# A change to a kernel

A Trainium2 kernel in raw Bass. Each change is traced through the code before it is run; then its result is given, and at the end why.

## The inputs

From the reference program:

~~~python
kernel_name = 'mk_decoder_preln_d1_seqx_r8_6d1da4'
~~~

The reference program's inputs, by name, type and shape:

~~~text
x: float32 [4, 512, 128]
ctx_1024: float32 [4, 77, 128]
mask_BxS2_ik0: int32 [4, 77]
L0_attn_Wq: float32 [128, 128]
L0_attn_bq: float32 [128]
L0_attn_Wk: float32 [128, 128]
L0_attn_bk: float32 [128]
L0_attn_Wv: float32 [128, 128]
L0_attn_bv: float32 [128]
L0_attn_Wo: float32 [128, 128]
L0_attn_bo: float32 [128]
L0_xattn_Wq: float32 [128, 128]
L0_xattn_bq: float32 [128]
L0_xattn_Wk: float32 [128, 128]
L0_xattn_bk: float32 [128]
L0_xattn_Wv: float32 [128, 128]
L0_xattn_bv: float32 [128]
L0_ffn_gate_weight: float32 [8, 128]
L0_ffn_w_gate: float32 [8, 64, 128]
L0_ffn_w_up: float32 [8, 64, 128]
L0_ffn_w_down: float32 [8, 128, 64]
L0_ffn_ws_gate: float32 [128, 128]
L0_ffn_ws_up: float32 [128, 128]
L0_ffn_ws_down: float32 [128, 128]
~~~

## The kernel

This version passes the check below. Parts that the changes do not touch are left out, as marked.

~~~python
import struct
from contextlib import ExitStack
import concourse.bass as bass
from concourse import mybir
ALU = mybir.AluOpType
ACT = mybir.ActivationFunctionType
AX_X = mybir.AxisListType.X
F32 = mybir.dt.float32
BF16 = mybir.dt.bfloat16
I32 = mybir.dt.int32
U32 = mybir.dt.uint32
P = 128
B = 4
N = 512
NT = N // P
H = 16
DK = P // H
NK = 77
E = 8
FC = 5
NPART = 3
QK = NPART * NPART * DK
ROWX = 96
KM = 96
KS = ROWX + NPART
KMX = ROWX + NPART
KSX = ROWX + 2 * NPART
SCALE = float(DK) ** -0.5
EPS = 1e-5
ROUTE = 2.5
TWO_ONES = struct.unpack("f", struct.pack("I", 0x3F803F80))[0]
START = 1
FAR = -1e30
MAX_TILES = [(qt, g, k) for qt, k in enumerate((4, 2, 1, 1)) for g in range(0, 4, k)]
NM = len(MAX_TILES)
XMAX_TILES = [(qt, h, n) for qt in range(NT) for h, n in ((0, 6), (6, 5), (11, 5))]
PIECES = ([[(g, 0, 0)] for g in range(4)]
          + [[(g, 1, 0), (g, 3, 384)] for g in range(4)]
          + [[(0, 2, 0), (1, 2, 256)], [(2, 2, 0), (3, 2, 256)]])
SETS = [(0, 4), (4, 8), (8, 10)]
GROUPS = [(half, e) for half in range(2) for e in range(2)]
SLOTS = 3 * len(GROUPS)
STEPS = 4
HEAD = SLOTS // 3
X_MAX = {(5, 0): (0, 1), (5, 1): (2, 3), (5, 2): (4, 5), (6, 0): (6, 7), (6, 1): (8, 9), (6, 2): (10, 11)}
X_SCORES = {(7, 2): (0,), (7, 3): (1,), (8, 0): (2, 3), (8, 1): (4, 5), (8, 2): (6, 7), (8, 3): (8, 9),
            (9, 0): (10,), (9, 1): (11,), (9, 2): (12,), (9, 3): (13,), (10, 0): (14,), (10, 1): (15,)}
X_VALUES = {(8, 2): 0, (9, 0): 1, (9, 3): 2, (10, 3): 3}
TPG = len(PIECES)
TILES = TPG * len(GROUPS)
POOL_TILES = (0, 3, 5, 8)
def heads(half, e):
    return slice(8 * half + e, 8 * half + 8, 2)
def head(half, e, g):
    return 8 * half + 2 * g + e
def on_pool(t):
    return t % TPG in POOL_TILES
def set_tiles(s):
    return range(TPG * (s // 3) + SETS[s % 3][0], TPG * (s // 3) + SETS[s % 3][1])
def applied_before(t, pool):
    return sum(on_pool(x) == pool for x in range(t + 1))
def kind_of(t):
    return 0 if t % TPG < 4 else 1 if t % TPG < 8 else 2
def first(b):
    return isinstance(b, int) and b == 0
BANK_USES = (4 + 4 * (NM + 1)) // 2
def front_uses(b):
    return 0 if first(b) else BANK_USES * b - 6
def max_uses(b, grp, last=False):
    if grp == 0:
        return BANK_USES * b + 2
    return BANK_USES * b + 8 + 6 * (grp - 1) + (2 if grp == 3 and not last else 0)
C_USES = 36
CT, KV, AT, OUT_PROJ, XNT, XQ, XMAX, XSCORE = 1, 2, 4, 5, 6, 7, 8, 20
HALF = (0, 3)
BETWEEN = (4, 6, 6, 6, 7)
def pairs_before(b, u):
    return 0 if first(b) else sum(n <= u for n in BETWEEN)
def c_uses(b, u):
    return (0 if first(b) else (C_USES // 2 + FC) * b - FC) + u // 2 + pairs_before(b, u)
def c_written(b, u):
    return (0 if first(b) else (C_USES + 2 * FC) * b - 2 * FC) + u + 2 * pairs_before(b, u) + 1
def between(b, c):
    return 0 if isinstance(b, int) and b == B - 1 else BETWEEN[c]
def e_uses(b, c, k):
    return (C_USES // 2 + FC) * (b + 1) - FC + (between(b, c) + 1 - k) // 2 + c
def e_written(b, c, k):
    return (C_USES + 2 * FC) * (b + 1) - 2 * FC + between(b, c) + 2 * c + k + 1
def s_tiles(i, j):
    tiles = set_tiles(i)
    return tiles[j:j + 1] if i % 3 < 2 else tiles if j == 0 else ()
GROUP_3 = {(5, 3): (0, 1), (6, 0): (2, 3), (6, 1): (4, 5), (6, 2): (6,), (6, 3): (7,),
           (7, 0): (8,), (7, 1): (9,), (7, 2): (10,)}
AHEAD = 4
def maxima(i, j):
    if 5 <= i < 8:
        return GROUP_3.get((i, j), ())
    if i % 3 < 2:
        n = AHEAD + 4 * (i % 3) + j
        return (n,) if n < NM else ()
    return (j,)
def max_group(s, i):
    grp = i // 3 + 1 + (i % 3 == 2)
    return s + grp // 4, grp % 4
def max_stage(i, last):
    return not (last and i >= SLOTS - 4)
def batches(engine, slot):
    def body(b, last=False):
        for i in range(HEAD, SLOTS):
            slot(i, s=b, c=None if first(b) else b - 1, last=last)
        for i in range(HEAD):
            slot(i, s=None if last else b + 1, c=b, e=None if first(b) else b - 1)
    for i in range(HEAD):
        slot(i, s=0)
# ... lines 115 to 122 left out
POOL_N, DVE_N = applied_before(TILES - 1, True), applied_before(TILES - 1, False)
def decoder_layer(nc, x, ctx_in, mask, w, bias_cols, bias_rows, wgu, wd, gate, squares, decay, sel, iota,
# ... lines 125 to 128 left out
    with ctx:
        def sb(name, shape, dt=F32):
            return ctx.enter_context(nc.sbuf_tensor(name, shape, dt))
        def sem(name):
            s = ctx.enter_context(nc.semaphore(name))
            counted.append(s)
            return s
        counted = []
        q_scr = nc.dram_tensor("q_scr", (NPART, P, N), BF16, kind="Internal").ap()
        k_scr = nc.dram_tensor("k_scr", (2 * NPART - 1, P, N), BF16, kind="Internal").ap()
        qx_scr = nc.dram_tensor("qx_scr", (NPART, P, N), BF16, kind="Internal").ap()
        mask_scr = nc.dram_tensor("mask_scr", (NPART, B, P), BF16, kind="Internal").ap()
        mx_scr = nc.dram_tensor("mx_scr", (NPART * 4, N), BF16, kind="Internal").ap()
        mxx_scr = nc.dram_tensor("mxx_scr", (NPART * H, N), BF16, kind="Internal").ap()
        kx_scr = nc.dram_tensor("kx_scr", (2 * NPART - 1, P, NK), BF16, kind="Internal").ap()
        w_sb = sb("w_sb", [P, 7, P])
        WQ, WK, WV, WO, WXQ, WXK, WXV = range(7)
# ... lines 146 to 188 left out
        at = sb("at", [P, NT, P])
# ... lines 190 to 232 left out
        ga = sb("ga", [P, N])
        hm = sb("hm", [P, FC, N])
        yo = sb("yo", [P, NT, P])
        bank = [ctx.enter_context(nc.psum_tensor(f"bank{i}", [P, N], F32)) for i in range(8)]
# ... lines 237 to 276 left out
        c_free = [sem("c_free0"), sem("c_free1")]
# ... lines 278 to 290 left out
        tanh_done = sem("tanh_done")
# ... lines 292 to 297 left out
            def _(sp):
                for s in counted:
                    sp.sem_inc(s, START)
        N_FIRST, N_W = 4, 8
        block = ctx.enter_context(nc.Block())
        @block.sync
        def _(sp):
# ... lines 305 to 319 left out
            def stack_rows(scr):
                return scr.rearrange("i (d h) t -> (i d) h t", h=H)
            def parts_out(b):
                sp.wait_ge(s_split, START + 6 * b + 6)
                sp.dma_start(q_scr.rearrange("i r t -> r i t"), q_part[:, :, :]).then_inc(scr_out, 16)
                sp.dma_start(k_scr[0:NPART].rearrange("i r t -> r i t"), k_part[:, :, :]).then_inc(scr_out, 16)
                sp.dma_start(k_scr[NPART:].rearrange("i r t -> r i t"), k_part[:, 0:NPART - 1, :])\
                  .then_inc(scr_out, 16)
# ... lines 328 to 337 left out
            def s_max_rows(b, grp, last):
                sp.wait_ge(mb_free[1], START + max_uses(b, grp, last) + NM // 2 + 1)
                sp.dma_start(mx_scr, mxT[:, :]).then_inc(max_row, 16)
                sp.wait_ge(max_row, START + 128 * b + 32 * grp + 16)
                sp.dma_start(Qs[ROWX:ROWX + NPART, heads(*GROUPS[grp]), :],
                             mx_scr.rearrange("(i h) t -> i h t", h=4)).then_inc(max_row, 16)
            def load_ctx(b):
                if not first(b):
                    sp.wait_ge(c_ready, START + c_written(b - 1, XMAX))
                sp.dma_start(cin[:, :], ctx_in[b]).then_inc(ctx_in_s, 16)
            def mask_row(b):
                sp.wait_ge(xpv_done, START + 4 * b)
                for i in reversed(range(NPART)):
                    sp.dma_start(Kx[ROWX + i:ROWX + i + 1, :, :],
                                 mask_scr[i:i + 1, bass.ds(b, 1), :].broadcast_to([1, H, P]))\
                      .then_inc(mask_rows, 16)
# ... lines 354 to 363 left out
            def x_queries(b):
                sp.wait_ge(x_split, START + 6 * b + 6)
                sp.dma_start(qx_scr.rearrange("i r t -> r i t"), qx_part[:, :, :]).then_inc(xscr_out, 16)
                sp.wait_ge(xscr_out, START + 48 * b + 48)
                for s in range(NPART):
                    row = DK * NPART * s
                    sp.dma_start(Qx[row:row + DK * NPART, :, :], stack_rows(qx_scr)).then_inc(xq_in, 16)
            def store_y(b):
                sp.wait_ge(y_ready, START + b + 1)
                sp.dma_start(out_v[b], yo[:, :, :]).then_inc(y_out, 16)
# ... lines 374 to 406 left out
        def _(pool):
            pool.memset(eps_sb[:, :], EPS)
            pool.memset(half_pow[:, :], -0.5).then_inc(preset, 1)
            def zero_rows(stack):
                return pool.memset(stack[0:ROWX, :, :].bitcast(F32), 0.0)
            def s_norm_step(b):
                pool.wait_ge(s_ln, START + 3 * b + 2)
                pool.tensor_tensor(ve[:, :], mv[:, :, 1], eps_sb[:, :], ALU.add).then_inc(s_rstd, 1)
                pool.wait_ge(s_rstd, START + 2 * b + 1)
                pool.tensor_tensor(rstd[:, :], ve[:, :], half_pow[:, :], ALU.pow).then_inc(s_rstd, 1)
            def s_bias(b):
                if not first(b):
                    pool.wait_ge(c_free[OUT_PROJ % 2], START + c_uses(b - 1, OUT_PROJ) + 1)
                pool.wait_ge(x_in, START + 16 * b + 16)
                pool.tensor_tensor(xb[:, :, :], xin[:, :, :], brow[:, 1:2, :].broadcast_to([P, NT, P]),
                                   ALU.add).then_inc(xb_done, 1)
            def s_values_in(b):
                pool.wait_ge(mb_free[1], START + front_uses(b) + 2)
                pool.wait_ge(pv_done, START + 12 * b)
                for e in range(2):
                    for t in range(NT):
                        v = v_sb[:, t].rearrange("p (g e d) -> p g e d", e=2, d=DK)[:, :, e, :]
                        bv = brow[:, 0].rearrange("p (g e d) -> p g e d", e=2, d=DK)[:, :, e, :]
                        last = pool.tensor_tensor(Vs[:, t, e:H:2, DK * e:DK * e + DK], v, bv, ALU.add)
                last.then_inc(v_in, 1)
            def x_norm_step(b, k):
                pool.wait_ge(x_ln, START + 6 * b + 3 * k + 2)
                pool.tensor_tensor(vex[:, :], mvx[:, :, 1], eps_sb[:, :], ALU.add).then_inc(x_rstd, 1)
                pool.wait_ge(x_rstd, START + 4 * b + 2 * k + 1)
                pool.tensor_tensor(rstdx[:, :], vex[:, :], half_pow[:, :], ALU.pow).then_inc(x_rstd, 1)
            def decay_tiles(b, s):
                for t in set_tiles(s):
                    if on_pool(t):
                        pool.wait_ge(exp_done, START + TILES * b + t + 1)
                        pool.tensor_tensor(Ps[:, t % TPG, :], Ps[:, t % TPG, :], dec[:, kind_of(t), :],
                                           ALU.mult).then_inc(dec_pool, 1)
# ... lines 443 to 481 left out
        def _(act):
            def copy(dst, src, signal):
                act.activation(dst, src, ACT.Copy).then_inc(signal, 1)
            def load_x(b):
                act.wait_ge(xb_done, START + b)
                act.wait_ge(s_ln, START + 3 * b)
                act.dma_start(xin[:, :, :], x_v[b]).then_inc(x_in, 16)
            def s_front(b):
                act.wait_ge(s_tr, START + b + 1)
                act.wait_ge(s_proj, START + 3 * b)
                copy(xnT[:, :], mx_bank[0][:, :], mb_free[0])
            def s_queries_keys(b):
                for i, part in ((0, q_part), (1, k_part)):
                    act.wait_ge(s_proj, START + 3 * b + 1 + i)
                    act.wait_ge(scr_out, START + 48 * b)
                    act.wait_ge(s_split, START + 6 * b)
                    ps = mx_bank[1 - i]
                    act.activation(qk_f[:, i, :], ps[:, :], ACT.Identity, bias=bcol[:, i:i + 1])
                    act.activation(part[:, 0, :], ps[:, :], ACT.Identity, bias=bcol[:, i:i + 1])\
                       .then_inc(mb_free[1 - i], 1)
            def s_max_row(b, grp):
                act.wait_ge(mx_tr, START + 4 * b + grp + 1)
                act.wait_ge(max_row, START + 128 * b + 32 * grp)
                copy(mxT[:, :], mx_bank[1][0:NPART * 4, 0:N // 2].bitcast(BF16), mb_free[1])
            def s_exp(b, i, t):
                act.wait_ge(sc_ready, START + TILES * b + t + 1)
                act.wait_ge(pv_done, START + (max(i - 2, 0) if first(b) else SLOTS * b + i - 2))
                act.activation(Ps[:, t % TPG, :], sc_bank[t % 2][:, :], ACT.Exp, scale=SCALE)\
                   .then_inc(exp_done, 1)
            def s_out(b, half):
                act.wait_ge(pv_done, START + SLOTS * b + 6 * half + 6)
                if not first(b):
                    act.wait_ge(c_ready, START + c_written(b - 1, XMAX))
                copy(Nh[:, half, :], s_bank[:, :], sb_free)
            def s_at(b):
                act.wait_ge(c_ready, START + c_written(b, AT))
                copy(atT[:, :], c_bank[AT % 2][:, :], c_free[AT % 2])
            def c_context(b):
                act.wait_ge(c_ready, START + c_written(b, CT))
                copy(cT[:, :], c_bank[CT % 2][:, 0:NK], c_free[CT % 2])
            def c_keys(b):
                act.wait_ge(c_ready, START + c_written(b, KV))
                act.wait_ge(xscr_out, START + 48 * b)
                act.activation(kx_f[:, :], c_bank[KV % 2][:, 0:NK], ACT.Identity, bias=bcol[:, 3:4])
                act.activation(kx_part[:, 0, :], c_bank[KV % 2][:, 0:NK], ACT.Identity, bias=bcol[:, 3:4])\
                   .then_inc(kx_ready, 1)
            def c_norm(b):
                act.wait_ge(c_ready, START + c_written(b, XNT))
                copy(xn2T[:, :], c_bank[XNT % 2][:, :], c_free[XNT % 2])
            def c_queries(b):
                act.wait_ge(c_ready, START + c_written(b, XQ))
                act.activation(qx_f[:, :], c_bank[XQ % 2][:, :], ACT.Identity, bias=bcol[:, 2:3])
                act.activation(qx_part[:, 0, :], c_bank[XQ % 2][:, :], ACT.Identity, bias=bcol[:, 2:3])\
                   .then_inc(c_free[XQ % 2], 1)
            def c_max_row(b):
                act.wait_ge(xb_ready, START + 10 * b + 1)
                act.wait_ge(xmax_row, START + 32 * b)
                copy(mxxT[:, :], x_bank[0:NPART * H, 0:N // 2].bitcast(BF16), xb_free)
                act.wait_ge(xb_free, START + 8 * b + 1)
                act.dma_start(mxx_scr, mxxT[:, :]).then_inc(xmax_row, 16)
            def c_max_stack(b):
                act.wait_ge(xmax_row, START + 32 * b + 16)
                act.dma_start(Qx[ROWX + NPART:ROWX + 2 * NPART, :, :], mxx_scr.rearrange("(i h) t -> i h t", h=H))\
                   .then_inc(xmax_row, 16)
            def c_exp(b, t):
                u = XSCORE + t
                act.wait_ge(c_ready, START + c_written(b, u))
                act.wait_ge(xpv_done, START + 4 * b + max(t // 4 - 1, 0))
                act.activation(Px[:, t % 8, :], c_bank[u % 2][:, :], ACT.Exp, scale=SCALE)\
                   .then_inc(c_free[u % 2], 1)
            def c_out(b, half):
                act.wait_ge(xpv_done, START + 4 * b + 2 * half + 2)
                copy(Nx[:, half, :], x_bank[:, :], xb_free)
            def experts_in(b):
                act.wait_ge(xb_ready, START + 10 * b + 4)
                copy(xeT[:, :], x_bank[:, :], xb_free)
            def logits(b):
                act.wait_ge(xb_ready, START + 10 * b + 5)
                act.activation(eg[:, :, :], x_bank[:, 0:NT * E].rearrange("p (t e) -> p t e", e=E),
                               ACT.Exp, scale=-1.0).then_inc(xb_free, 1)
            def expert(b, c):
                act.wait_ge(c_ready, START + e_written(b, c, 0))
                act.activation(th[:, :], c_bank[0][:, :], ACT.Tanh, scale=0.5).then_inc(tanh_done, 1)
            def weights(b):
                act.wait_ge(xb_ready, START + 10 * b + 6)
                copy(combT[0:NPART * E, :], x_bank[0:NPART * E, 0:N // 2].bitcast(BF16), xb_free)
            def slot(i, s=None, c=None, e=None, last=False):
                for j in range(STEPS):
                    at = (i, j)
                    if s is not None:
                        for t in s_tiles(i, j):
                            s_exp(s, i, t)
                        if i % 3 == 2 and j == 0 and not (last and i == 11):
                            s_max_row(s + (i == 11), (i // 3 + 1) % 4)
                        if at == (6, 2):
                            s_out(s, 0)
                        elif not last:
                            if at == (4, 0):
                                load_x(s + 1)
                            elif at == (5, 0):
                                s_front(s + 1)
                            elif at == (5, 1):
                                s_queries_keys(s + 1)
                    if c is not None:
                        for t in X_SCORES.get(at, ()):
                            c_exp(c, t)
                        if at == (0, 2):
                            s_out(c, 1)
                            c_context(c)
                        elif at == (0, 3):
                            c_keys(c)
# ... lines 593 to 604 left out
                        elif at == (10, 3):
                            c_out(c, 1)
                    if e is not None:
                        if at == (0, 1):
                            experts_in(e)
                        elif at == (0, 3):
                            logits(e)
                        elif at == (1, 0):
                            expert(e, 0)
                        elif at == (2, 0):
                            weights(e)
                            expert(e, 1)
                        elif at == (2, 2):
                            expert(e, 2)
                        elif at == (2, 3):
                            expert(e, 3)
                        elif at == (3, 0):
                            expert(e, 4)
            act.wait_ge(first_in, 16 * N_FIRST)
            s_front(0)
            s_queries_keys(0)
            s_max_row(0, 0)
            act.wait_ge(preset, 6)
            batches(act, slot)
        @block.vector
        def _(dve):
            def carry(i):
                dve.memset(spare[0:1, i:i + 1], 0.0)
            def norm_stats(src, st, m, steps, at):
                for t in range(NT):
                    last = dve.bn_stats(st[:, t, :], src[:, t, :])
                last.then_inc(steps, 1)
                dve.wait_ge(steps, START + at + 1)
                carry(0)
                for t in range(NT):
                    last = dve.bn_aggr(m[:, t, :], st[:, t, :])
                last.then_inc(steps, 1)
            def norm_apply(src, m, r, dst, steps, at, scale_sem, scale_at):
                dve.wait_ge(steps, START + at + 2)
                dve.wait_ge(scale_sem, START + scale_at)
                for t in range(NT):
                    last = dve.tensor_scalar(dst[:, t, :], src[:, t, :], m[:, t, 0:1], r[:, t:t + 1],
                                             ALU.subtract, ALU.mult)
                last.then_inc(steps, 1)
            def s_stats(b):
                dve.wait_ge(x_in, START + 16 * b + 16)
                norm_stats(xin, stats, mv, s_ln, 3 * b)
            def s_apply(b):
                dve.wait_ge(s_tr, START + b)
                norm_apply(xin, mv, rstd, xn, s_ln, 3 * b, s_rstd, 2 * b + 2)
            def s_front(b):
                n = front_uses(b)
                dve.wait_ge(scr_out, START + 48 * b)
                for i, part in ((0, q_part), (1, k_part)):
                    dve.wait_ge(mb_free[1 - i], START + n + 1 + i)
                    dve.tensor_tensor(qk_r[:, i, :], qk_f[:, i, :], part[:, 0, :], ALU.subtract)\
                       .then_inc(s_split, 1)
                for i, part in ((0, q_part), (1, k_part)):
                    dve.wait_ge(s_split, START + 6 * b + 1 + i)
                    dve.tensor_copy(part[:, 1, :], qk_r[:, i, :]).then_inc(s_split, 1)
                for i, part in ((0, q_part), (1, k_part)):
                    dve.wait_ge(s_split, START + 6 * b + 3 + i)
                    dve.tensor_tensor(part[:, 2, :], qk_r[:, i, :], part[:, 1, :], ALU.subtract)\
                       .then_inc(s_split, 1)
            def s_value_rows(b):
                dve.wait_ge(s_proj, START + 3 * b + 3)
                dve.wait_ge(v_in, START + b)
                dve.tensor_copy(v_sb[:, :, :], mx_bank[1][:, :].rearrange("p (t d) -> p t d", d=P))\
                   .then_inc(mb_free[1], 1)
            def s_max(b, grp, n, last):
                base = max_uses(b, grp, last)
                qt, g, k = MAX_TILES[n]
                dve.wait_ge(max_ready, START + 4 * NM * b + NM * grp + n + 1)
                if n == 0:
                    dve.wait_ge(mx_split, START + 16 * b + 4 * grp)
                w = P * (qt + 1)
                dve.tensor_reduce(mx[:, qt, g:g + k],
                                  mx_bank[n % 2][:, 0:k * w].rearrange("p (h k) -> p h k", k=w),
                                  axis=AX_X, op=ALU.max, negate=True).then_inc(mb_free[n % 2], 1)
                if n == NM - 1:
                    dve.wait_ge(mb_free[0], START + base + (NM + 1) // 2)
                    dve.wait_ge(mb_free[1], START + base + NM // 2)
                    dve.wait_ge(mx_tr, START + 4 * b + grp)
                    split(mx, mx_r, mx_part, mx_split, 16 * b + 4 * grp)
            def split(src, rest, part, steps, at):
                dve.tensor_copy(part[:, :, 0, :], src[:, :, :]).then_inc(steps, 1)
                dve.wait_ge(steps, START + at + 1)
                dve.tensor_tensor(rest[:, :, :], src[:, :, :], part[:, :, 0, :], ALU.subtract).then_inc(steps, 1)
                dve.wait_ge(steps, START + at + 2)
                dve.tensor_copy(part[:, :, 1, :], rest[:, :, :]).then_inc(steps, 1)
                dve.wait_ge(steps, START + at + 3)
                dve.tensor_tensor(part[:, :, 2, :], rest[:, :, :], part[:, :, 1, :], ALU.subtract)\
                   .then_inc(steps, 1)
            def s_decay(b, t):
                if not on_pool(t):
                    dve.wait_ge(exp_done, START + TILES * b + t + 1)
                    dve.tensor_tensor(Ps[:, t % TPG, :], Ps[:, t % TPG, :], dec[:, kind_of(t), :],
                                      ALU.mult).then_inc(dec_dve, 1)
# ... lines 703 to 715 left out
            def s_tail(b, half):
                u = HALF[half]
                if half:
                    dve.wait_ge(c_free[HALF[0] % 2], START + c_uses(b, HALF[0]) + 1)
                normalise(b, half, c_bank[u % 2], den, at, c_ready, c_written(b, u), s_norm, 2 * b + half,
                          c_free[u % 2])
            def s_result(b):
                dve.wait_ge(c_ready, START + c_written(b, OUT_PROJ))
                dve.wait_ge(xb_done, START + b + 1)
                dve.wait_ge(x_norm, START + 3 * b)
                dve.tensor_tensor(x1[:, :, :], c_bank[OUT_PROJ % 2][:, :].rearrange("p (t d) -> p t d", d=P),
                                  xb[:, :, :], ALU.add).then_inc(c_free[OUT_PROJ % 2], 1)
            def c_keys(b):
                dve.wait_ge(kx_ready, START + b + 1)
                dve.wait_ge(xpv_done, START + 4 * b)
                for e in range(2):
                    src = c_bank[KV % 2][0:NK, P:2 * P].rearrange("p (g e d) -> p g e d", e=2, d=DK)[:, :, e, :]
                    bv = brow[0:NK, 2, :].rearrange("p (g e d) -> p g e d", e=2, d=DK)[:, :, e, :]
                    last = dve.tensor_tensor(Vx[0:NK, e:H:2, DK * e:DK * e + DK], src, bv, ALU.add)
                last.then_inc(c_free[KV % 2], 1)
                dve.tensor_tensor(kx_r[:, :], kx_f[:, :], kx_part[:, 0, :], ALU.subtract).then_inc(x_split, 1)
                dve.wait_ge(x_split, START + 6 * b + 1)
                dve.tensor_copy(kx_part[:, 1, :], kx_r[:, :]).then_inc(x_split, 1)
                dve.wait_ge(x_split, START + 6 * b + 2)
                dve.tensor_tensor(kx_part[:, 2, :], kx_r[:, :], kx_part[:, 1, :], ALU.subtract)\
                   .then_inc(x_split, 1)
            def c_stats(b):
                dve.wait_ge(c_free[OUT_PROJ % 2], START + c_uses(b, OUT_PROJ) + 1)
                norm_stats(x1, statsx, mvx, x_ln, 6 * b)
            def c_apply(b):
                norm_apply(x1, mvx, rstdx, xn2, x_ln, 6 * b, x_rstd, 4 * b + 2)
            def c_front(b):
                dve.wait_ge(c_free[XQ % 2], START + c_uses(b, XQ) + 1)
                dve.tensor_tensor(qx_r[:, :], qx_f[:, :], qx_part[:, 0, :], ALU.subtract).then_inc(x_split, 1)
                dve.wait_ge(x_split, START + 6 * b + 4)
                dve.tensor_copy(qx_part[:, 1, :], qx_r[:, :]).then_inc(x_split, 1)
                dve.wait_ge(x_split, START + 6 * b + 5)
                dve.tensor_tensor(qx_part[:, 2, :], qx_r[:, :], qx_part[:, 1, :], ALU.subtract)\
                   .then_inc(x_split, 1)
            def c_max(b, n):
                qt, h, k = XMAX_TILES[n]
                u = XMAX + n
                dve.wait_ge(c_ready, START + c_written(b, u))
                dve.tensor_reduce(mxx[:, qt, h:h + k],
                                  c_bank[u % 2][:, 0:k * NK].rearrange("p (h k) -> p h k", k=NK),
                                  axis=AX_X, op=ALU.max, negate=True).then_inc(c_free[u % 2], 1)
            def c_max_split(b):
                for k in range(2):
                    dve.wait_ge(c_free[k], START + c_uses(b, XSCORE))
                split(mxx, mxx_r, mxx_part, xmx_split, 4 * b)
            def c_tail(b, half):
                if half:
                    dve.wait_ge(xb_free, START + 8 * b + 4)
                normalise(b, half, x_bank, denx, atx, xb_ready, 10 * b + 2 + half, x_norm,
                          3 * b + half, xb_free)
            def c_result(b):
                dve.wait_ge(xb_free, START + 8 * b + 5)
                dve.wait_ge(y_ready, START + b)
                dve.tensor_tensor(x2[:, :, :], x1[:, :, :], atx[:, :, :], ALU.add).then_inc(x_norm, 1)
                dve.wait_ge(x_norm, START + 3 * b + 3)
                norm_stats(x2, statsx, mvx, x_ln, 6 * b + 3)
# ... lines 777 to 793 left out
            def routing_weights(b):
                at = 12 * b
                dve.wait_ge(g_step, START + at + 4)
                dve.tensor_copy(topf[:, :, :], topi[:, :, 0:2])
                dve.reciprocal(wsum[:, :, :], wsum[:, :, :]).then_inc(g_step, 1)
                dve.wait_ge(g_step, START + at + 5)
                dve.scalar_tensor_tensor(topw[:, :, :], top[:, :, 0:2], ROUTE, wsum[:, :, :].broadcast_to([P, NT, 2]),
                                         ALU.mult, ALU.mult).then_inc(g_step, 1)
                dve.wait_ge(g_step, START + at + 6)
                for k in range(2):
                    for t in range(NT):
                        last = dve.tensor_scalar(comb[:, k, t, :], iota_sb[:, :], topf[:, t, k:k + 1],
                                                 topw[:, t, k:k + 1], ALU.is_equal, ALU.mult)
                last.then_inc(g_step, 1)
                dve.wait_ge(g_step, START + at + 7)
                dve.tensor_tensor(comb_f[:, :, :], comb[:, 0], comb[:, 1], ALU.add).then_inc(g_step, 1)
            def routing_split(b):
                at = 12 * b
                dve.wait_ge(g_step, START + at + 8)
                split(comb_f, comb_r, comb_part, g_step, at + 8)
            def expert(b, c):
                dve.wait_ge(tanh_done, START + FC * b + c + 1)
                dve.scalar_tensor_tensor(ga[:, :], th[:, :], 1.0, c_bank[0][:, :],
                                         ALU.add, ALU.mult).then_inc(c_free[0], 1)
                dve.wait_ge(c_ready, START + e_written(b, c, 1))
                dve.wait_ge(c_free[0], START + e_uses(b, c, 0) + 1)
                dve.scalar_tensor_tensor(hm[:, c, :], ga[:, :], 0.5, c_bank[1][:, :],
                                         ALU.mult, ALU.mult).then_inc(c_free[1], 1)
            def expert_weight(b, c):
                if c < FC - 1:
                    dve.wait_ge(xb_ready, START + 10 * b + 7 + c)
                    dve.wait_ge(c_free[1], START + e_uses(b, c, 1) + 1)
                    dve.tensor_tensor(hm[:, c, :], hm[:, c, :], x_bank[:, :], ALU.mult)\
                       .then_inc(gate_done, 1)
            def result(b):
                dve.wait_ge(down_done, START + b + 1)
                dve.wait_ge(y_out, START + 16 * b)
                dve.tensor_tensor(yo[:, :, :], x_bank[:, :].rearrange("p (t d) -> p t d", d=P), x2[:, :, :],
                                  ALU.add).then_inc(y_ready, 1)
            def slot(i, s=None, c=None, e=None, last=False):
                for j in range(STEPS):
                    at = (i, j)
                    if s is not None:
                        if at == (5, 2) and not last:
                            s_value_rows(s + 1)
                        if max_stage(i, last):
                            for n in maxima(i, j):
                                s_max(*max_group(s, i), n, last)
                        if at == (5, 3) and not last:
                            s_front(s + 1)
                        if j:
                            for t in s_tiles(i, j - 1):
                                s_decay(s, t)
                        if j == STEPS - 1:
                            for t in s_tiles(i, j):
                                s_decay(s, t)
                        if not last:
                            if at == (4, 2):
                                s_stats(s + 1)
                            elif at == (4, 3):
                                s_apply(s + 1)
                    if c is not None:
                        for n in X_MAX.get(at, ()):
                            c_max(c, n)
                        if at == (0, 1):
                            s_tail(c, 0)
                        elif at == (0, 3):
                            c_keys(c)
                            s_tail(c, 1)
                        elif at == (2, 0):
                            s_result(c)
                            c_stats(c)
                        elif at == (2, 3):
                            c_apply(c)
                        elif at == (3, 3):
                            c_front(c)
                        elif at == (6, 2):
                            c_max_split(c)
                        elif at == (11, 0):
# ... lines 873 to 878 left out
                    if e is not None:
                        if at == (1, 0):
                            routing(e)
                        elif at == (1, 1):
                            expert(e, 0)
                        elif at == (1, 2):
                            routing_weights(e)
                        elif at == (1, 3):
                            routing_split(e)
                        elif at == (2, 1):
                            expert(e, 1)
                            expert_weight(e, 0)
                        elif at == (2, 2):
                            expert_weight(e, 1)
                        elif at == (2, 3):
                            expert(e, 2)
                            expert_weight(e, 2)
                        elif at == (3, 0):
                            expert(e, 3)
                            expert_weight(e, 3)
                        elif at == (3, 1):
                            expert(e, 4)
                        elif at == (3, 3):
                            result(e)
            dve.memset(Ks[0:ROWX, :, :].bitcast(F32), 0.0).then_inc(set_up, 1)
            s_stats(0)
            s_apply(0)
            dve.wait_ge(first_in, 16 * N_FIRST)
            dve.tensor_copy(id_b[:, :], id_f)
            dve.tensor_copy(diag_b[:, :], diag_f).then_inc(set_up, 1)
# ... lines 909 to 914 left out
            dve.wait_ge(preset, 4)
            for n in range(NM):
                s_max(0, 0, n, False)
            for n in range(AHEAD):
                s_max(0, 1, n, False)
            dve.wait_ge(mask_in, 16)
# ... lines 921 to 938 left out
        def _(pe):
            def mm(dst, lhsT, rhs, start=True, stop=True):
                return pe.matmul(dst, lhsT, rhs, start=start, stop=stop, skip_group_check=True)
            def s_front(b):
                n = front_uses(b)
                pe.wait_ge(s_ln, START + 3 * b + 3)
                pe.wait_ge(mb_free[0], START + n)
                for t in range(NT):
                    last = pe.transpose(mx_bank[0][:, P * t:P * t + P], xn[:, t, :], id_f)
                last.then_inc(s_tr, 1)
            def s_project(b):
                n = front_uses(b)
                pe.wait_ge(mb_free[0], START + n + 1)
                pe.wait_ge(mb_free[1], START + n)
                mm(mx_bank[1][:, :], w_sb[:, WQ, :], xnT[:, :]).then_inc(s_proj, 1)
                mm(mx_bank[0][:, :], w_sb[:, WK, :], xnT[:, :]).then_inc(s_proj, 1)
                pe.wait_ge(mb_free[1], START + n + 1)
                for t in range(NT):
                    last = mm(mx_bank[1][:, P * t:P * t + P], xnT[:, P * t:P * t + P], w_sb[:, WV, :])
                last.then_inc(s_proj, 1)
            def s_max(b, grp, n, last):
                half, e = GROUPS[grp]
                qt, g0, k = MAX_TILES[n]
                w = P * (qt + 1)
                if n == 0:
                    pe.wait_ge(stack_in[half], START + 96 * b + 96)
                pe.wait_ge(mb_free[n % 2], START + max_uses(b, grp, last) + n // 2)
                for i in range(k):
                    h = head(half, e, g0 + i)
                    mm(mx_bank[n % 2][:, w * i:w * i + w], Qs[0:KM, h, P * qt:P * qt + P],
                       Ks[0:KM, h, 0:w], stop=False)
                    ins = mm(mx_bank[n % 2][:, w * i + w - P:w * i + w], id_b[:, :], diag_b[:, :],
                             start=False)
                ins.then_inc(max_ready, 1)
            def s_max_turn(b, grp, last):
                pe.wait_ge(mx_split, START + 16 * b + 4 * grp + 4)
                pe.wait_ge(mb_free[1], START + max_uses(b, grp, last) + NM // 2)
                for t in range(NT):
                    ins = pe.transpose(mx_bank[1][:, P // 2 * t:P // 2 * (t + 1)].bitcast(BF16),
                                       mx_part[:, t].rearrange("p i h -> p (i h)"), id_b[:, :])
                ins.then_inc(mx_tr, 1)
            def s_scores(b, t):
# ... lines 981 to 983 left out
                if t >= 2:
                    pe.wait_ge(exp_done, START + TILES * b + t - 1)
                else:
                    pe.wait_ge(exp_done, START + TILES * b)
                for g, kt, c in PIECES[t % TPG]:
# ... lines 989 to 993 left out
            def s_values(b, s):
# ... lines 995 to 1002 left out
                for i, g, kt, c in sorted(pieces, key=lambda p: (p[2], p[1])):
                    h = head(half, e, g)
                    w = N - P * kt
                    last = mm(s_bank[32 * g:32 * g + 32, P * kt:N], Vs[:, kt, h, :], Ps[:, i, c:c + w],
                              start=(e == 0 and kt == 0), stop=(e == 1 and kt == 2))
                last.then_inc(pv_done, 1)
            def c_use(b, u):
                pe.wait_ge(c_free[u % 2], START + c_uses(b, u))
                return c_bank[u % 2]
            def s_tail(b, half):
                pe.wait_ge(sb_free, START + 2 * b + 1 + half)
                ps = c_use(b, HALF[half])
                for t in range(NT):
                    last = pe.transpose(ps[:, P * t:P * t + P], Nh[:, half, P * t:P * t + P], id_f)
                last.then_inc(c_ready, 1)
            def s_at(b):
                pe.wait_ge(c_free[HALF[1] % 2], START + c_uses(b, HALF[1]) + 1)
                ps = c_use(b, AT)
                for t in range(NT):
                    last = pe.transpose(ps[:, P * t:P * t + P], at[:, t, :], id_f)
                last.then_inc(c_ready, 1)
            def s_out_proj(b):
                pe.wait_ge(c_free[AT % 2], START + c_uses(b, AT) + 1)
                ps = c_use(b, OUT_PROJ)
                for t in range(NT):
                    last = mm(ps[:, P * t:P * t + P], atT[:, P * t:P * t + P], w_sb[:, WO, :])
                last.then_inc(c_ready, 1)
            def c_context(b):
                ps = c_use(b, CT)
                pe.wait_ge(ctx_in_s, START + 16 * b + 16)
                pe.transpose(ps[:, 0:NK], cin[:, :], sq_f[0:NK, 0, 0:NK]).then_inc(c_ready, 1)
            def c_keys(b):
                pe.wait_ge(c_free[CT % 2], START + c_uses(b, CT) + 1)
                ps = c_use(b, KV)
                mm(ps[:, 0:NK], w_sb[:, WXK, :], cT[:, :])
                mm(ps[0:NK, P:2 * P], cT[:, :], w_sb[:, WXV, :]).then_inc(c_ready, 1)
            def c_norm(b):
                pe.wait_ge(x_ln, START + 6 * b + 3)
                ps = c_use(b, XNT)
                for t in range(NT):
                    last = pe.transpose(ps[:, P * t:P * t + P], xn2[:, t, :], id_f)
                last.then_inc(c_ready, 1)
            def c_queries(b):
                pe.wait_ge(c_free[XNT % 2], START + c_uses(b, XNT) + 1)
                ps = c_use(b, XQ)
                mm(ps[:, :], w_sb[:, WXQ, :], xn2T[:, :]).then_inc(c_ready, 1)
# ... lines 1049 to 1059 left out
            def c_max_turn(b):
                pe.wait_ge(xmx_split, START + 4 * b + 4)
                pe.wait_ge(y_ready, START + b)
                for t in range(NT):
                    last = pe.transpose(x_bank[:, P // 2 * t:P // 2 * (t + 1)].bitcast(BF16),
                                        mxx_part[:, t].rearrange("p i h -> p (i h)"), id_b[:, :])
                last.then_inc(xb_ready, 1)
            def c_score(b, t):
                if t == 0:
                    pe.wait_ge(xmax_row, START + 32 * b + 32)
                h = head(t // 8, t // 4 % 2, t % 4)
                ps = c_use(b, XSCORE + t)
                mm(ps[:, :], Kx[0:KSX, h, :], Qx[0:KSX, h, :]).then_inc(c_ready, 1)
            def c_values(b, v):
                for k in range(2):
                    pe.wait_ge(c_free[k], START + c_uses(b, XSCORE + 4 * v) + 2)
                if v % 2 == 0:
                    pe.wait_ge(xb_free, START + 8 * b + 1 + v // 2)
                for g in range(4):
                    last = mm(x_bank[32 * g:32 * g + 32, :], Vx[:, head(v // 2, v % 2, g), :],
                              Px[:, 4 * (v % 2) + g, :], start=v % 2 == 0, stop=v % 2 == 1)
                last.then_inc(xpv_done, 1)
            def c_tail(b, half):
                pe.wait_ge(xb_free, START + 8 * b + 3 + half)
                for t in range(NT):
                    last = pe.transpose(x_bank[:, P * t:P * t + P], Nx[:, half, P * t:P * t + P], id_f)
                last.then_inc(xb_ready, 1)
            def experts_in(b):
                pe.wait_ge(x_ln, START + 6 * b + 6)
                pe.wait_ge(xb_free, START + 8 * b + 5)
                for t in range(NT):
                    last = pe.transpose(x_bank[:, P * t:P * t + P], xe[:, t, :], id_f)
                last.then_inc(xb_ready, 1)
            def logits(b):
                pe.wait_ge(xb_free, START + 8 * b + 6)
                for t in range(NT):
                    last = mm(x_bank[:, E * t:E * t + E], xeT[:, P * t:P * t + P], gate_sb[:, :])
                last.then_inc(xb_ready, 1)
            def expert(b, c):
                for k, w in enumerate((wgu_sb[:, 0], wgu_sb[:, 1])):
                    pe.wait_ge(c_free[k], START + e_uses(b, c, k))
                    mm(c_bank[k][:, :], w[:, P * c:P * c + P], xeT[:, :]).then_inc(c_ready, 1)
            def weights(b):
                pe.wait_ge(g_step, START + 12 * b + 12)
                pe.wait_ge(xb_free, START + 8 * b + 7)
                for t in range(NT):
                    last = pe.transpose(x_bank[:, P // 2 * t:P // 2 * (t + 1)].bitcast(BF16),
                                        comb_part[:, t].rearrange("p i e -> p (i e)"), id_b[:, :])
                last.then_inc(xb_ready, 1)
            def expert_weight(b, c):
                if c:
                    pe.wait_ge(gate_done, START + 4 * b + c)
                else:
                    pe.wait_ge(xb_free, START + 8 * b + 8)
                mm(x_bank[:, :], sel_b[:, c, :], combT[:, :]).then_inc(xb_ready, 1)
            def experts_out(b):
                pe.wait_ge(gate_done, START + 4 * b + 4)
                pe.wait_ge(c_free[1], START + e_uses(b, FC - 1, 1) + 1)
                for t in range(NT):
                    for c in range(FC):
                        last = mm(x_bank[:, P * t:P * t + P], hm[:, c, P * t:P * t + P], wd_sb[:, c, :],
                                  start=c == 0, stop=c == FC - 1)
                last.then_inc(down_done, 1)
            def slot(i, s=None, c=None, e=None, last=False):
                for j in range(STEPS):
                    at = (i, j)
                    if s is not None:
                        for t in s_tiles(i, j):
                            s_scores(s, t)
                        if i and j == 1:
                            s_values(s, i - 1)
                        if at == (10, 3) and not last:
                            s_max_turn(s + 1, 0, last)
                        elif at in ((2, 0), (5, 0), (8, 0)):
                            s_max_turn(s, i // 3 + 1, last)
                        if not last:
                            if at == (5, 0):
                                s_front(s + 1)
                            elif at == (5, 1):
                                s_project(s + 1)
                        if max_stage(i, last):
                            for n in maxima(i, j):
                                s_max(*max_group(s, i), n, last)
                    if c is not None:
                        for n in X_MAX.get(at, ()):
                            c_max(c, n)
                        if at in X_VALUES:
                            c_values(c, X_VALUES[at])
# ... lines 1148 to 1151 left out
                        elif at == (0, 1):
                            s_values(c, SLOTS - 1)
                            c_context(c)
                        elif at == (0, 2):
                            c_keys(c)
                        elif at == (0, 3):
                            s_tail(c, 1)
                        elif at == (1, 1):
                            s_at(c)
                        elif at == (1, 3):
                            s_out_proj(c)
                        elif at == (3, 0):
                            c_norm(c)
                        elif at == (3, 2):
                            c_queries(c)
                        elif at == (6, 3):
                            c_max_turn(c)
                        elif at == (11, 0):
                            c_tail(c, 0)
                        elif at == (11, 1):
                            c_tail(c, 1)
                    if e is not None:
                        if at == (0, 0):
                            experts_in(e)
                        elif at == (0, 2):
                            logits(e)
                        elif at == (1, 0):
                            expert(e, 0)
                        elif at == (2, 0):
                            weights(e)
                            expert(e, 1)
                        elif at == (2, 1):
                            expert_weight(e, 0)
                        elif at == (2, 2):
                            expert_weight(e, 1)
                            expert(e, 2)
                        elif at == (2, 3):
                            expert_weight(e, 2)
                            expert(e, 3)
                        elif at == (3, 0):
                            expert_weight(e, 3)
                            expert(e, 4)
                        elif at == (3, 2):
                            experts_out(e)
            pe.wait_ge(first_in, 16 * N_FIRST)
            s_front(0)
            s_project(0)
            pe.wait_ge(set_up, 2)
            for n in range(NM):
                s_max(0, 0, n, False)
            s_max_turn(0, 0, False)
            for n in range(AHEAD):
                s_max(0, 1, n, False)
            pe.wait_ge(w_in, 16 * N_W)
# ... lines 1206 to 1208 left out
def kernel(**inputs):
# ... lines 1210 to 1219 left out
    def by_dim(w):
        return w.reshape(*w.shape[:-1], H, DK).swapaxes(-1, -2).reshape(w.shape)
    arrays = {
        "x": a["x"], "ctx_in": a["ctx_1024"], "mask": a["mask_BxS2_ik0"],
# ... lines 1224 to 1235 left out
        "iota": np.tile(np.arange(E, dtype=np.float32), (P, 1)),
# ... lines 1237 to 1239 left out
    args = {k: nc.dram_tensor(k, v.shape, mybir.dt.from_np(v.dtype), kind="ExternalInput").ap()
            for k, v in arrays.items()}
    out = nc.dram_tensor("out", (B, N, P), F32, kind="ExternalOutput").ap()
    decoder_layer(nc, out=out, **args)
    return run(nc, [arrays], core_ids=[0]).results[0]["out"]
~~~

## The check

Each version is built for the chip and then run in the instruction-level simulator with its race detector on. The run must end, and the outputs must be finite and agree with the reference within bounds. A version can fail by a data race, a semaphore race, a deadlock, NaN or inf, wrong values, a read of memory that it has not written, or a refusal by the build. The simulator fills memory that was never written with NaN and refuses most reads of bytes that still belong to an earlier tile.

## Change 1, to the kernel above

~~~diff
--- before.py
+++ after.py
@@ -73,7 +73,7 @@
 C_USES = 36
 CT, KV, AT, OUT_PROJ, XNT, XQ, XMAX, XSCORE = 1, 2, 4, 5, 6, 7, 8, 20
 HALF = (0, 3)
-BETWEEN = (4, 6, 6, 6, 7)
+BETWEEN = (4, 5, 6, 6, 7)
 def pairs_before(b, u):
     return 0 if first(b) else sum(n <= u for n in BETWEEN)
 def c_uses(b, u):
@@ -89,15 +89,14 @@
 def s_tiles(i, j):
     tiles = set_tiles(i)
     return tiles[j:j + 1] if i % 3 < 2 else tiles if j == 0 else ()
-GROUP_3 = {(5, 3): (0, 1), (6, 0): (2, 3), (6, 1): (4, 5), (6, 2): (6,), (6, 3): (7,),
-           (7, 0): (8,), (7, 1): (9,), (7, 2): (10,)}
+GROUP_3 = {(6, 0): (0, 1), (6, 1): (2, 3), (6, 2): (4, 5), (6, 3): (6, 7), (7, 0): (8,), (7, 1): (9,), (7, 2): (10,)}
 AHEAD = 4
 def maxima(i, j):
     if 5 <= i < 8:
         return GROUP_3.get((i, j), ())
     if i % 3 < 2:
-        n = AHEAD + 4 * (i % 3) + j
-        return (n,) if n < NM else ()
+        n = AHEAD + 5 * (i % 3) + j
+        return tuple(range(n, min(n + 1 + (i % 3 == 0 and j == 3), NM)))
     return (j,)
 def max_group(s, i):
     grp = i // 3 + 1 + (i % 3 == 2)
@@ -578,9 +577,9 @@
                         elif not last:
                             if at == (4, 0):
                                 load_x(s + 1)
-                            elif at == (5, 0):
+                            elif at == (5, 1):
                                 s_front(s + 1)
-                            elif at == (5, 1):
+                            elif at == (5, 2):
                                 s_queries_keys(s + 1)
                     if c is not None:
                         for t in X_SCORES.get(at, ()):
@@ -611,14 +610,15 @@
                             logits(e)
                         elif at == (1, 0):
                             expert(e, 0)
+                        elif at == (1, 3):
+                            expert(e, 1)
                         elif at == (2, 0):
                             weights(e)
-                            expert(e, 1)
-                        elif at == (2, 2):
+                        elif at == (2, 1):
                             expert(e, 2)
                         elif at == (2, 3):
                             expert(e, 3)
-                        elif at == (3, 0):
+                        elif at == (3, 1):
                             expert(e, 4)
             act.wait_ge(first_in, 16 * N_FIRST)
             s_front(0)
@@ -812,6 +812,8 @@
                 dve.wait_ge(g_step, START + at + 8)
                 split(comb_f, comb_r, comb_part, g_step, at + 8)
             def expert(b, c):
+                if c:
+                    dve.wait_ge(c_free[1], START + e_uses(b, c - 1, 1) + 1)
                 dve.wait_ge(tanh_done, START + FC * b + c + 1)
                 dve.scalar_tensor_tensor(ga[:, :], th[:, :], 1.0, c_bank[0][:, :],
                                          ALU.add, ALU.mult).then_inc(c_free[0], 1)
@@ -834,12 +836,12 @@
                 for j in range(STEPS):
                     at = (i, j)
                     if s is not None:
-                        if at == (5, 2) and not last:
+                        if at == (5, 3) and not last:
                             s_value_rows(s + 1)
                         if max_stage(i, last):
                             for n in maxima(i, j):
                                 s_max(*max_group(s, i), n, last)
-                        if at == (5, 3) and not last:
+                        if at == (6, 0) and not last:
                             s_front(s + 1)
                         if j:
                             for t in s_tiles(i, j - 1):
@@ -860,7 +862,7 @@
                         elif at == (0, 3):
                             c_keys(c)
                             s_tail(c, 1)
-                        elif at == (2, 0):
+                        elif at == (2, 1):
                             s_result(c)
                             c_stats(c)
                         elif at == (2, 3):
@@ -885,18 +887,20 @@
                             routing_weights(e)
                         elif at == (1, 3):
                             routing_split(e)
+                        elif at == (2, 0):
+                            expert(e, 1)
                         elif at == (2, 1):
-                            expert(e, 1)
                             expert_weight(e, 0)
                         elif at == (2, 2):
+                            expert(e, 2)
                             expert_weight(e, 1)
                         elif at == (2, 3):
-                            expert(e, 2)
                             expert_weight(e, 2)
                         elif at == (3, 0):
                             expert(e, 3)
+                        elif at == (3, 1):
                             expert_weight(e, 3)
-                        elif at == (3, 1):
+                        elif at == (3, 2):
                             expert(e, 4)
                         elif at == (3, 3):
                             result(e)
@@ -1133,9 +1137,9 @@
                         elif at in ((2, 0), (5, 0), (8, 0)):
                             s_max_turn(s, i // 3 + 1, last)
                         if not last:
-                            if at == (5, 0):
+                            if at == (5, 1):
                                 s_front(s + 1)
-                            elif at == (5, 1):
+                            elif at == (5, 2):
                                 s_project(s + 1)
                         if max_stage(i, last):
                             for n in maxima(i, j):
@@ -1158,7 +1162,7 @@
                             s_tail(c, 1)
                         elif at == (1, 1):
                             s_at(c)
-                        elif at == (1, 3):
+                        elif at == (2, 0):
                             s_out_proj(c)
                         elif at == (3, 0):
                             c_norm(c)
@@ -1177,21 +1181,22 @@
                             logits(e)
                         elif at == (1, 0):
                             expert(e, 0)
+                        elif at == (1, 3):
+                            expert(e, 1)
                         elif at == (2, 0):
                             weights(e)
-                            expert(e, 1)
                         elif at == (2, 1):
                             expert_weight(e, 0)
+                            expert(e, 2)
                         elif at == (2, 2):
                             expert_weight(e, 1)
-                            expert(e, 2)
                         elif at == (2, 3):
                             expert_weight(e, 2)
                             expert(e, 3)
-                        elif at == (3, 0):
+                        elif at == (3, 1):
                             expert_weight(e, 3)
                             expert(e, 4)
-                        elif at == (3, 2):
+                        elif at == (3, 3):
                             experts_out(e)
             pe.wait_ge(first_in, 16 * N_FIRST)
             s_front(0)
~~~

### Trace

1. The hunks in order:
 - `BETWEEN[1]` goes 6 to 5: it sets counts on `c_free[0/1]` and `c_ready`, banks `c_bank[0/1]`.
 - `GROUP_3` starts at (6,0); `maxima` uses stride 5 plus a double at j==3: `mx_bank[0/1]`, `mb_free`, `max_ready`.
 - ACT: `s_front` to (5,1), `s_queries_keys` to (5,2); experts 1, 2, 4 to (1,3), (2,1), (3,1).
 - DVE: new `c_free[1]` wait in `expert`; `s_value_rows` (5,3), `s_front` (6,0), `s_result`/`c_stats` (2,1); experts 1, 2, 4 at (2,0), (2,2), (3,2); weight 3 at (3,1).
 - PE: front (5,1), project (5,2), out_proj (2,0); experts 1, 2, 4 at (1,3), (2,1), (3,1); weight 3 at (3,1); `experts_out` (3,3).

2. Do `BETWEEN` and PE's order agree? PE uses of the c banks: u=0..3 by (0,3), pair 0 at (1,0), AT u=4 at (1,1), pair 1 at (1,3), OUT_PROJ u=5 at (2,0), pair 2 at (2,1), pair 3 at (2,3), XNT u=6 at (3,0), pair 4 at (3,1), XQ u=7 at (3,2). Uses before each pair: 4, 5, 6, 6, 7, which is the new tuple. Within one `at`, `c` work precedes `e` work.

3. Counts relative to the batch base. Pair 1: `e_uses` k=0 is (5+1)//2+1 = 4 (u 0, 2, 4, pair 0); k=1 is 5//2+1 = 3 (u 1, 3, pair 0). `e_written(…,1,0)` = 5+2+1 = 8; by hand 4 uses + 2 + AT + 1 = 8. OUT_PROJ: `c_uses` = 2+2 = 4 (1, 3, p0, p1), `c_written` = 5+4+1 = 10, also right. Pair 2: 3+2 = 5 on bank 0, 3+2 = 5 on bank 1. XNT: 3+4 = 7. Pair 4: 4+4 = 8 and 3+4 = 7. XQ: 3+5 = 8. u≥8 sees all five pairs as before. For the last batch `between` is 0, giving c on each bank; no `c` uses are interleaved there.

4. Are the bank counters safe from being met by another increment? ACT and DVE both increment `c_free[k]`, but each PE use first waits for the preceding use's release through `c_use` or `e_uses`. Increments on a bank are therefore chained, and a larger value implies the smaller ones.

5. Does `ga` get overwritten early? `expert(c)` writes `ga` while the `hm` instruction of c-1 may read it. Before, OUT_PROJ on bank 1 stood between pairs 0 and 1 and waited for pair 0's release; now only AT on bank 0 does. The new line `dve.wait_ge(c_free[1], START + e_uses(b, c - 1, 1) + 1)` covers it: for c=1, 2+0+1 = 3, exactly pair 0's release, issued earlier on DVE. It cannot block for ever. `th` is guarded since PE's pair c, k=0 waits for bank 0's release by DVE's read of `th` for c-1.

6. Cycle around (1,3)-(2,1). PE (1,3) pair 1 needs AT released by ACT `s_at`, and pair 0 released at DVE (1,1). ACT `expert(e, 1)` at (1,3) waits for that matmul, so ACT's `s_at` must be at or before the `c` part of (1,3). ACT's line for it lies in the omitted part of `slot`; PE issues the transpose at (1,1) and nothing printed places the copy late. PE (2,0): scores, turn, `s_max`, then out_proj needs c_free[1]=4 from DVE (2,0) `expert(e, 1)`, whose tanh was produced at ACT (1,3). DVE (2,0) needs only PE's `s_max` of (2,0), issued before out_proj. DVE (2,1) `s_result` then needs PE (2,0), and PE (2,1) pair 2 k=1 needs `s_result`; PE `expert_weight(e,0)` is issued first. This closes.

7. (2,2)-(3,3). DVE (2,2) `expert(e,2)` needs ACT (2,1); `expert_weight(e,1)` needs xb_ready 10b+8 from PE (2,2), which waits for gate_done 4b+1 from DVE (2,1). DVE (2,3): c_apply, weight 2. PE (2,3) pair 3 needs DVE (2,2). PE (3,0) XNT needs bank 0 count 7, from DVE (3,0) `expert(e,3)`, tanh from ACT (2,3). PE (3,1) pair 4 needs XNT released by ACT `c_norm`. The old ACT `expert(4)` at (3,0) also needed that release, so `c_norm` stands no later than (3,0) on ACT. PE (3,2) XQ needs pair 4's bank 1 release, DVE (3,2), tanh at ACT (3,1). PE (3,3) `experts_out` waits for gate_done 4b+4 from DVE (3,1) and for bank 1 count 8; DVE `result` at (3,3) follows. No cycle.

8. Is `x_bank` still serial? `weights`, copy, weight 0..3 keep their order and `xb_free`/`gate_done` waits; only pair matmuls on `c_bank` move between them. `hm[:, c, :]` is multiplied in place after `c_free[1] >= e_uses(b,c,1)+1`, its own write.

9. `maxima`: NM = 1+2+4+4 = 11. i%3==0 gives 4, 5, 6, then `range(7, 9)` = 7, 8. i%3==1 gives 9, 10, then `range(11, 11)` and `range(12, 11)`, both empty. i%3==2 outside slot 5 gives 0..3. Group 3: 0-1, 2-3, 4-5, 6-7, 8, 9, 10. Each n appears once, ascending, and PE and DVE share the function. n=8 on bank 0 waits for n=6, reduced at j=2.

10. Front counts for batch s+1: n = 26s+20. Group 2 ends at 26s+14+6 = 26s+20 with its turn at PE (5,0) and ACT row copy (5,0). PE (5,1) transposes into bank 0, ACT (5,1) releases to +21; PE (5,2) projects, ACT (5,2) releases bank 1 to +21 and bank 0 to +22; DVE (5,3) releases bank 1 to +22. Group 3 starts at `max_uses` = 26s+8+12+2 = 26s+22. In the last batch the +2 is dropped and no front runs. Splits: n=10 at DVE (1,1), (4,1), (7,2), (10,1), before turns at (2,0), (5,0), (8,0), (10,3).

11. Does moving DVE `s_front` behind group 3's n=0,1 at (6,0) make a cycle with SP? PE (6,0) issues group 2's scores before `s_max`; those presumably need group 2's max rows from SP. If SP waited in `parts_out` (for s_split) ahead of `s_max_rows` for group 2, then SP would wait for DVE (6,0), DVE for PE `s_max`, PE for SP. SP's slot table is left out. Group 2's row copy is released at (5,0), before any projection, so rows first is the natural order; this stays a residual risk, not a finding. The new stacks are first needed at (8,0), after `s_front`.

12. `c_stats` moving to (2,1): x_ln still gets 1 and 2 before `c_apply` at (2,3). Pool's `x_norm_step` and `s_bias` may block a little longer; DVE (2,1) needs PE only up to (2,0), whose printed values call is set 0 at (1,1), so Pool blocked in slot 2 closes no cycle visible here.

13. Weighing: counters, bank order and tile coverage all agree with the new schedule. The riskiest new access is the `ga` rewrite in `expert(1)`, closed by the added `c_free[1]` wait. What remains is unseen ordering in SP and of ACT's `s_at`, where a fault would be a deadlock. The forecast is a pass.

Verdict before the run: it passes the check (chance of passing: 84 in 100).

### Result

The version passed the check.

## Why change 1 passed

A near version failed with a data race:

~~~text
RaceCondition: Single-core race (core 0)
WRITE(ga) without proper synchronization with prior op READ(ga) which is DVE instruction #850, but this WRITE is only synchronized with DVE instructions through #849.
Prior Instruction I-3313 : DVE TensorScalarPtr wait:S[c_free0]>=90 out=[dt.float32@hm_set+512:[[2560, 128], [1, 512]]] in=[dt.float32@ga_set:[[512, 128], [1, 512]], 0.5, dt.float32@bank6_set:[[512, 128], [1, 512]]] op0=AluOpType.mult reverse0=False op1=AluOpType.mult reverse1=False apply_transpose=False is_tensor_scalar_addr=False is_scalar_tensor_tensor=True is_tensor_tensor_scan=False negate_second_output=False  update:S[c_free1]++1
[cut]
~~~

From that version to this one:

~~~diff
--- before.py
+++ after.py
@@ -813,4 +813,6 @@
                 split(comb_f, comb_r, comb_part, g_step, at + 8)
             def expert(b, c):
+                if c:
+                    dve.wait_ge(c_free[1], START + e_uses(b, c - 1, 1) + 1)
                 dve.wait_ge(tanh_done, START + FC * b + c + 1)
                 dve.scalar_tensor_tensor(ga[:, :], th[:, :], 1.0, c_bank[0][:, :],
~~~

The easiest break is same-engine reuse of `ga`: `expert(c)` rewrites the tile that the `hm` instruction of c-1 reads. The message shows that the checker wants a semaphore between them even on one engine.

The near version's message pins the pair. Its output `hm_set+512` is `hm[:, 1, :]`, so c=1. Its wait of 90 on `c_free0` equals `START + e_uses(b, c, 0) + 1` for b=3: 1+88+1, with 88 = 23·4-5+0+1. The racing WRITE is therefore `expert(3, 2)` overwriting `ga`.

The passing kernel ran `expert_weight(e, 1)` at (2,2), before `expert(e, 2)` at (2,3). Its wait `START + e_uses(b, c, 1) + 1` observed pair 1's `hm` write. The change puts `expert(e, 2)` first. The `c_free[1]` wait of `expert_weight(e, 0)` observes only pair 0. In earlier batches `s_result` and `c_stats` at (2,1) also cover pair 1, because OUT_PROJ follows it on bank 1. The last batch has no such use (`between` is 0).

The added `dve.wait_ge(c_free[1], START + e_uses(b, c - 1, 1) + 1)` waits for 1+88+1 = 90 at c=2, which is exactly that `hm` instruction's increment.

On a chip. No chip run of this version is shown, and a pass in the simulator leaves that open.

The trace in hindsight. The forecast was right. Step 5 decided it: it found the `ga` reuse and the added wait that closes it, but on the wrong pair.

Step 13, "The riskiest new access is the `ga` rewrite in `expert(1)`", is false: it is `expert(2)` in batch 3. Pair 0 is likely already observed through `routing_weights`, whose `g_step` wait of at+5 needs a reciprocal issued after that `hm` write.

Step 6, "needs only PE's `s_max` of (2,0)", is false: `expert(e, 1)` also waits for pair 1's `c_ready` from PE (1,3). That is earlier, so no cycle follows.

Step 12, "DVE (2,1) needs PE only up to (2,0), whose printed values call is set 0 at (1,1)", is false: `maxima(2, 1)` is `(1,)`, so DVE (2,1) first runs `s_max` for n=1. That needs PE's `s_max` of (2,1), which PE issues after `s_values` of set 1 at (2,1).

The counts in steps 3, 9 and 10 recount correctly. Steps 6, 7, 11 and 12 leaned on left-out `slot` lines; the pass settles their deadlock doubts for the simulator.

To carry over. When same-engine instructions that share a scratch tile are reordered, check for each pair which wait observed the earlier reader. Repeat this for the last batch, where the interleaved work that supplied such a wait is absent.
